# A change to a kernel

A Trainium2 kernel in raw Bass. Each change is traced through the code before it is run; then its result is given, and at the end why.

## The inputs

From the reference program:

~~~python
kernel_name = 'mk_adj_seq_d1_adj_512_87d4fe'
~~~

The reference program's inputs, by name, type and shape:

~~~text
x: float32 [8192, 512]
adj: int32 [8192, 8192]
L0_gnn_W: float32 [512, 64]
L0_gnn_a: float32 [128, 1]
L0_gnn_fc_w: float32 [512, 64]
L0_gnn_fc_b: float32 [512]
L0_gnn_ln1_g: float32 [512]
L0_gnn_ln1_b: float32 [512]
L0_gnn_ln2_g: float32 [512]
L0_gnn_ln2_b: float32 [512]
L0_gnn_fc1_w: float32 [1024, 512]
L0_gnn_fc1_b: float32 [1024]
L0_gnn_fc2_w: float32 [512, 1024]
L0_gnn_fc2_b: float32 [512]
~~~

## The kernel

This version passes the check below. Parts that the changes do not touch are left out, as marked.

~~~python
from contextlib import ExitStack
import numpy as np
import concourse.bass as bass
from concourse import mybir
ALU = mybir.AluOpType
ACT = mybir.ActivationFunctionType
AX_X = mybir.AxisListType.X
RMAX = bass.bass_isa.ReduceOp.max
F32 = mybir.dt.float32
F32R = mybir.dt.float32r
BF16 = mybir.dt.bfloat16
I32 = mybir.dt.int32
P = 128
N = 8192
D = 512
F = D // 8
HID = 2 * D
SLOPE = 0.2
EPS = 1e-5
KT = D // P
HT = HID // P
NT = N // P
BLK = 512
NB = N // BLK
TB = BLK // P
PAIR = 2
NQ = NT // PAIR
RA = 4
RM = 2
SUB = 256
NS = BLK // SUB
TS = SUB // P
GROUP_CHAIN = 2
EPI_CHAIN = 6
MLP_CHAIN = 2
FC1_AT = (0, 1, 3, 4, 5, 7, 8, 9)
GELU_AT = tuple(c + 2 for c in FC1_AT)
SPLIT_AT = tuple(c + 3 for c in FC1_AT)
FC2_AT = tuple(c + 4 for c in FC1_AT)
FC_AT = (5, 7)
X2_AT = (7, 9)
XN_AT = (8, 11)
XT_AT = (9, 12)
HI_AT = (11, 14)
LO_AT = (12, 15)
Y_AT = 15
STORE_AT = 5
# ... lines 48 to 53 stand in the diff
    with ctx:
        def sb(name, shape, dt):
            return ctx.enter_context(nc.sbuf_tensor(name, shape, dt))
        def bank(name):
            return ctx.enter_context(nc.psum_tensor(name, [P, 512], F32))
        def sem(name):
            return ctx.enter_context(nc.semaphore(name))
        wpos = sb("wpos", [P, NT, 2 * F], F32R)
        wneg = sb("wneg", [P, NT, 2 * F], F32R)
        fc1_hi = sb("fc1_hi", [P, KT, HID], F32R)
        fc1_lo = sb("fc1_lo", [P, KT, HID], F32R)
        fc2_hi = sb("fc2_hi", [P, HT, D], F32R)
        fc2_lo = sb("fc2_lo", [P, HT, D], F32R)
        mpos = sb("mpos", [P, RM, PAIR * BLK], F32R)
        mneg = sb("mneg", [P, RM, PAIR * BLK], F32R)
        h2_hi = sb("h2_hi", [P, KT, SUB], F32R)
        h2_lo = sb("h2_lo", [P, KT, SUB], F32R)
        m_hi = sb("m_hi", [P, 2, SUB], F32R)
        m_lo = sb("m_lo", [P, 2, SUB], F32R)
        fcw2 = sb("fcw2", [P, D], F32)
        ident = sb("ident", [P, P], F32)
        ones = sb("ones", [P, P], F32)
        negd = sb("negd", [P, NT], F32)
        den_pos = sb("den_pos", [P, NT, 3], BF16)
# ... lines 78 to 94 stand in the diff
        wh_all = part(26, 16).rearrange("p (t f) -> p t f", t=NT)
        full = part(0, 16).rearrange("p (t f) -> p t f", t=NT)
        sact = part(16, 2)[0:NT, 0:3 * P].rearrange("p (c n) -> p c n", c=3)
        adj_ring = part(0, 16).bitcast(I32).rearrange("p (r n) -> p r n", r=RA)
        sign_ring = part(16, 4).bitcast(BF16).rearrange("p (r n) -> p r n", r=RM)
        s_bc = part(20, 4).rearrange("p (r n) -> p r n", r=2)
        a_bc = part(24, 2)
        c_bc = part(26, 2)
        comb = part(28, 2)
        x2 = [part(30 + 4 * i, 4).rearrange("p (t n) -> p t n", t=TS) for i in range(2)]
        xn = part(38, 2)
        tmp = xn
        gl = part(40, 2).rearrange("p (r n) -> p r n", r=2)
        fcb_bc = part(42, 2)
        tail3 = part(40, 1).bitcast(BF16)[0:3, :]
        bias3 = part(44, 1).bitcast(BF16)
        ones3 = part(45, 1).bitcast(BF16)[:, 0:P]
        small = part(42, 4)
        wsb = small[:, 0:KT * F].rearrange("p (k f) -> p k f", k=KT)
        a2 = sb("a2", [F, 2], F32)
        g1 = sb("g1", [P, KT], F32)
        b1 = sb("b1", [P, KT], F32)
        g2 = sb("g2", [P, KT], F32)
        b2 = sb("b2", [P, KT], F32)
        fc1b = sb("fc1b", [P, HT], F32)
        small = small[:, KT * F:].rearrange("p (a n) -> p a n", n=NT)
        sd = small[:, 0:2, :]
        sac = small[:, 2:5, :]
        cols = small[:, 5:9, :]
        bd = small[:, 9:11, :]
        dmax = sb("dmax", [P, 2], F32)
        warm = sb("warm", [P, 2], F32)
        no_nb = sb("no_nb", [P, TB], F32)
        den1 = sb("den1", [P, TB], F32)
        rden = sb("rden", [P, TB], F32)
# ... lines 130 to 147 stand in the diff
        var1 = sem("var1")
        rstd1 = sem("rstd1")
        xn1 = sem("xn1")
        xt1 = sem("xt1")
        h1 = sem("h1")
        wht_ps = sem("wht_ps")
        wht_sb = sem("wht_sb")
        whj_ps = sem("whj_ps")
        whj_sb = sem("whj_sb")
        dmax_part = sem("dmax_part")
        dmax_all = sem("dmax_all")
        cols_set = sem("cols_set")
        exps_set = sem("exps_set")
        sact_ps = sem("sact_ps")
        sact_sb = sem("sact_sb")
        sac_out = sem("sac_out")
        mean_ps = sem("mean_ps")
        split_chain = sem("split_chain")
# ... lines 166 to 186 left out
        bias_chain = sem("bias_chain")
        bias3_made = sem("bias3_made")
# ... lines 189 to 205 left out
        y_made = sem("y_made")
        out_done = [sem("out_done0"), sem("out_done1")]
        block = ctx.enter_context(nc.Block())
        CONSTS = 10
        def has_store(ib, half):
            return not isinstance(ib, int) or 0 <= 2 * ib - 4 + half < 2 * NB - 2
        def blocks(eng, emit):
            emit(0, 0, True, ((False, False), (False, False)))
            emit(1, 1, True, ((False, True), (True, True)))
            with eng.Fori(1, NB // 2) as bi:
                emit(bi * 2, 0, True, ((True, True), (True, True)))
                emit(bi * 2 + 1, 1, True, ((True, True), (True, True)))
            emit(NB, 0, False, ((True, True), (True, True)))
# ... lines 219 to 226 stand in the diff
                             (g1[:, :], ln1_g), (b1[:, :], ln1_b), (g2[:, :], ln2_g), (b2[:, :], ln2_b),
                             (fc1b[:, :], fc1_b),
# ... lines 229 to 235 stand in the diff
                    sp.wait_ge(xin_free, g + 1)
                    sp.dma_start(xin[par], xg[bass.ds(g, 1)].rearrange("g p t n -> (g p) t n")
                                 ).then_inc(xin_in[par], 16)
            sp.wait_ge(sact_sb, 3)
            for c in range(3):
# ... lines 241 to 252 stand in the diff
                    n = 2 * ib - 3 + half
                    if attn:
                        sp.wait_ge(adj_free, ib * NQ + (q + 1))
# ... lines 256 to 261 stand in the diff
                            sp.dma_start(dst, sac_dram[k:k + 1, bass.ds(ib * BLK, BLK)]
                                         .broadcast_to([P, BLK])).then_inc(ac_in, 16)
                        sp.wait_ge(s_free, ib + 1)
                        nxt = (ib + 1) % NB
                        sp.dma_start(s_bc[:, 1 - par, :], sac_dram[0:1, bass.ds(nxt * BLK, BLK)]
                                     .broadcast_to([P, BLK])).then_inc(s_in[1 - par], 16)
                    odd = half % 2
                    if c == STORE_AT and has_store(ib, half):
                        sp.wait_ge(y_made, n * TS + TS)
                        sp.sem_inc(carrier, 1)
                        sp.dma_start(os_[bass.ds(n - 1, 1)].rearrange("n p t d -> (n p) t d"), x2[odd]
                                     ).then_inc(out_done[odd], 16)
                    if c == LOAD_AT and front:
                        if has_store(ib, half):
                            sp.wait_ge(out_done[odd], (ib - 1) * 16)
                            sp.sem_inc(carrier, 1)
                        sp.dma_start(x2[odd], xs[bass.ds(n + 1, 1)].rearrange("n p t d -> (n p) t d")
                                     ).then_inc(x_in[odd], 16)
            blocks(sp, block_sp)
            for n in range(2 * NB - 2, 2 * NB):
                sp.wait_ge(y_made, n * TS + 2 * TS)
                sp.dma_start(os_[n], x2[n % 2]).then_inc(out_done[n % 2], 16)
            for odd in range(2):
                sp.wait_ge(out_done[odd], NB * 16)
            sp.wait_ge(s_in[0], (NB // 2 + 1) * 16)
        @block.gpsimd
        def _(pool):
            pool.memset(warm[:, :], 0.0).then_inc(consts_set, 1)
# ... lines 290 to 302 stand in the diff
                    n = 2 * ib - 3 + half
# ... lines 304 to 309 stand in the diff
                                                   ).then_inc(xb_made, 1)
                        for t in range(TS):
                            if front and c == X2_AT[t]:
                                pool.wait_ge(var2, n * TS + (TS + t + 1))
                                pool.tensor_tensor(rstd[:, t:t + 1], var_eps[:, t:t + 1],
                                                   minus_half[:, t:t + 1], ALU.pow).then_inc(rstd2, 1)
                        for h in range(HT):
                            if back and c == SPLIT_AT[h]:
                                pool.wait_ge(mhi_made, n * HT + (h + 1))
                                pool.tensor_tensor(m_lo[:, h % 2, :], gl[:, h % 2, :],
                                                   m_hi[:, h % 2, :].bitcast(F32), ALU.subtract
                                                   ).then_inc(m_made, 1)
            blocks(pool, block_pool)
        @block.scalar
        def _(act):
            act.sem_inc(masks, 2 * RM)
            act.sem_inc(whj_sb, 2)
# ... lines 327 to 352 stand in the diff
            act.wait_ge(phase1_done, 1)
            def block_act(ib, par, attn, steps):
                act.activation(warm[:, 1:2], warm[:, 0:1], ACT.Gelu)
                for q in range(NQ):
                    half, c = divmod(q, HALF)
                    back, front = steps[half]
                    n = 2 * ib - 3 + half
                    if attn:
                        act.wait_ge(signed, ib * NQ + (q + 1))
                        act.wait_ge(masks_free, ib * NQ + (q + 1))
                        src = sign_ring[:, q % RM, :]
                        act.activation(mpos[:, q % RM, :], src, ACT.Relu, scale=2.0).then_inc(masks, 1)
                        act.activation(mneg[:, q % RM, :], src, ACT.Relu, scale=-2.0).then_inc(masks, 1)
                    for h in range(HT):
                        if back and c == GELU_AT[h]:
                            act.wait_ge(f_ps, n * HT + (h + 2))
                            act.wait_ge(m_made, n * HT + (h + 1))
                            act.activation(gl[:, h % 2, :], ps_f[h % 2][:, 0:SUB], ACT.Gelu,
                                           bias=fc1_bias[:, h:h + 1]).then_inc(gelu_made, 1)
                    for t in range(TS):
                        if front and c == HI_AT[t]:
                            act.wait_ge(xt2, n * TS + (TS + t + 2))
                            if t == 0:
                                act.wait_ge(f_ps, n * HT + (HT + 1))
                            act.copy(h2_hi[:, :, t * P:(t + 1) * P],
                                     ps_x[:, :].rearrange("p (k n) -> p k n", k=KT)).then_inc(h2hi_made, 1)
            blocks(act, block_act)
        @block.vector
        def _(dve):
            dve.memset(mean_wh[:, :], 0.0).then_inc(consts_set, 1)
            dve.sem_inc(xin_free, 2)
            dve.sem_inc(adj_free, RA)
# ... lines 385 to 431 stand in the diff
            dve.wait_ge(dmax_all, 1)
            dve.tensor_scalar(cols[:, 0, :], sd[:, 1, :], dmax[:, 1:2], None, ALU.subtract).then_inc(cols_set, 1)
            dve.tensor_scalar(cols[:, 1, :], sd[:, 0, :], dmax[:, 1:2], None, ALU.add).then_inc(cols_set, 1)
            dve.tensor_scalar(cols[:, 2, :], sd[:, 0, :], dmax[:, 1:2], 0.0, ALU.add, ALU.min).then_inc(cols_set, 1)
            dve.tensor_scalar(cols[:, 3, :], sd[:, 0, :], dmax[:, 1:2], 0.0, ALU.add, ALU.max).then_inc(cols_set, 1)
            dve.wait_ge(exps_set, 2)
            step = 1
# ... lines 439 to 479 stand in the diff
                return (ib - par) * 8 + 16
            def sign(ib, par, q):
                dve.wait_ge(masks, ib * (2 * NQ) + (2 * q + 2))
                for u in range(PAIR):
                    j = PAIR * q + u
                    ins = dve.tensor_scalar(sign_ring[:, q % RM, u * BLK:(u + 1) * BLK], s_bc[:, par, :],
                                            negd[:, j:j + 1], 0.5, ALU.is_ge, ALU.subtract)
                ins.then_inc(sign_made, 1)
                if q == NQ - 1:
                    dve.wait_ge(sign_made, ib * NQ + NQ)
                    dve.sem_inc(s_free, 1)
            def mask_sign(ib, q):
                k = ib * NQ + q
                dve.wait_ge(sign_made, k + 1)
                dve.wait_ge(adj_in[q % RA], ib * (16 * NQ // RA) + 16 * (q // RA + 1))
                dve.scalar_tensor_tensor(out=sign_ring[:, q % RM, :], in0=adj_ring[:, q % RA, :], scalar=0.0,
                                         in1=sign_ring[:, q % RM, :], op0=ALU.is_gt, op1=ALU.mult
                                         ).then_inc(signed, 1)
                dve.wait_ge(signed, k + 1)
                dve.sem_inc(adj_free, 1)
            def epilogue(ib, q):
                e = ib * EPI_CHAIN
                if q == 0:
# ... lines 503 to 505 left out
                    dve.tensor_tensor(comb, a_bc, ps_pos[:, :], ALU.mult).then_inc(epi_chain, 1)
                    dve.tensor_tensor(tmp, c_bc, ps_neg[:, :], ALU.mult).then_inc(epi_chain, 1)
                    dve.wait_ge(epi_chain, e + 1)
                    h = P // 2
                    dve.tensor_tensor(a_bc[0:h, :], a_bc[0:h, :], ps_den[0:h, :], ALU.mult).then_inc(den_parts, 1)
                    dve.tensor_tensor(a_bc[h:P, :], c_bc[h:P, :], ps_den[h:P, :], ALU.mult).then_inc(den_parts, 1)
                if q == 1:
                    dve.wait_ge(den_parts, ib * 2 + 2)
                    dve.sem_inc(attn_ps_free, 1)
                    dve.wait_ge(epi_chain, e + 2)
                    dve.tensor_tensor(comb, comb, tmp, ALU.add).then_inc(epi_chain, 1)
                if q == 3:
                    dve.wait_ge(den_col, ib + 1)
                    dve.tensor_scalar(no_nb[:, :], ps_x[:, 0:TB], 0.0, None, ALU.is_equal).then_inc(epi_chain, 1)
                    dve.wait_ge(epi_chain, e + 4)
                    dve.tensor_tensor(den1[:, :], no_nb[:, :], ps_x[:, 0:TB], ALU.add).then_inc(epi_chain, 1)
                    dve.wait_ge(epi_chain, e + 5)
                    dve.sem_inc(den_col_read, 1)
                    dve.reciprocal(rden[:, :], den1[:, :]).then_inc(epi_chain, 1)
                if q == 5:
# ... lines 526 to 529 left out
                    dve.scalar_tensor_tensor(out=comb, in0=c_bc, scalar=mean_wh[:, 0:1], in1=comb,
                                             op0=ALU.mult, op1=ALU.add).then_inc(comb_made, 1)
                    dve.wait_ge(comb_made, ib + 1)
                    dve.sem_inc(ac_free, 1)
            def rows_and_stats(n, half, t):
# ... lines 535 to 538 left out
                dve.scalar_tensor_tensor(out=slot, in0=ps_x[:, :], scalar=rden[:, tile:tile + 1], in1=slot,
                                         op0=ALU.mult, op1=ALU.add).then_inc(x2_made, 1)
                dve.wait_ge(x2_made, n * TS + (t + 1))
                dve.bn_stats(stats[:, t, :], slot).then_inc(mlp_chain, 1)
                dve.wait_ge(mlp_chain, c + 1)
                dve.sem_inc(carrier, 1)
                dve.bn_aggr(mv[:, t, :], stats[:, t, :]).then_inc(mlp_chain, 1)
                dve.wait_ge(mlp_chain, c + 2)
                dve.tensor_scalar(var_eps[:, t:t + 1], mv[:, t, 1:2], EPS, None, ALU.add).then_inc(var2, 1)
            def normalise(n, half, t):
                dve.wait_ge(rstd2, n * TS + (t + 1))
                dve.wait_ge(xt2, n * TS + (t + 1))
                dve.tensor_scalar(xn, x2[half][:, t, :], mv[:, t, 0:1], rstd[:, t:t + 1],
                                  ALU.subtract, ALU.mult).then_inc(xn2, 1)
            def low_half(n, t):
                dve.wait_ge(h2hi_made, n * TS + (t + 1))
                cut = slice(t * P, (t + 1) * P)
                dve.tensor_tensor(h2_lo[:, :, cut], ps_x[:, :].rearrange("p (k n) -> p k n", k=KT),
                                  h2_hi[:, :, cut].bitcast(F32), ALU.subtract).then_inc(h2_made, 1)
            def gelu_high(n, h):
                dve.wait_ge(gelu_made, n * HT + (h + 3))
                dve.wait_ge(m_free, n * HT + (h + 1))
                dve.tensor_copy(m_hi[:, h % 2, :], gl[:, h % 2, :]).then_inc(mhi_made, 1)
            def finish_rows(n, half):
                dve.wait_ge(y_ps, n + 1)
                for t in range(TS):
                    slot = x2[1 - half][:, t, :]
                    dve.tensor_tensor(slot, ps_y[t][:, :], slot, ALU.add).then_inc(y_made, 1)
            def block_dve(ib, par, attn, steps):
                if attn:
                    dve.wait_ge(s_in[par], s_loads(ib, par))
                    sign(ib, par, 0)
                for q in range(NQ):
                    half, c = divmod(q, HALF)
                    back, front = steps[half]
                    n = 2 * ib - 3 + half
                    if attn:
# ... lines 576 to 581 stand in the diff
                        if back and c == SPLIT_AT[h]:
                            gelu_high(n, h)
                    for t in range(TS):
                        if front and c == LO_AT[t]:
                            low_half(n + 1, t)
                        if front and c == X2_AT[t]:
                            rows_and_stats(n + 1, half, t)
                        if front and c == XN_AT[t]:
                            normalise(n + 1, half, t)
                    if back and c == Y_AT:
                        finish_rows(n, half)
# ... lines 593 to 641 stand in the diff
                if q == 0:
                    pe.wait_ge(attn_ps_free, ib + 1)
                r = q % RM
                for u in range(PAIR):
                    j = PAIR * q + u
                    cut = slice(u * BLK, (u + 1) * BLK)
                    pe.matmul(ps_pos[:, :], wpos[:, j, :], mpos[:, r, cut], start=(j == 0), stop=(j == NT - 1))
                    pe.matmul(ps_neg[:, :], wneg[:, j, :], mneg[:, r, cut], start=(j == 0), stop=(j == NT - 1))
                for c, (m, dw) in enumerate(((mpos, den_pos), (mneg, den_neg))):
                    for u in range(PAIR):
                        j = PAIR * q + u
                        o = 32 * (2 * c + u)
                        half = m[:, r, u * BLK:(u + 1) * BLK].bitcast(BF16)[:, 1::2]
                        ins = pe.matmul(ps_den[o:o + 3, :], dw[:, j, :], half, start=(q == 0), stop=(q == NQ - 1),
                                        tile_position=(0, o))
                ins.then_inc(masks_free, 1)
                if q == NQ - 1:
                    pe.wait_ge(masks_free, ib * NQ + (NQ + RM))
                    pe.sem_inc(attn_ps, 1)
            def denominators(ib, q):
                if q == 1:
                    pe.wait_ge(den_parts, ib * 2 + 2)
                    for t in range(TB):
                        ins = pe.matmul(ps_x[:, t:t + 1], a_bc[:, t * P:(t + 1) * P], ones[:, 0:1],
                                        start=True, stop=True)
                    ins.then_inc(den_col, 1)
                if q == 3:
                    pe.wait_ge(den_col_read, ib + 1)
                    pe.matmul(ps_x[:, :], ones[:, :], a_bc, start=True, stop=True).then_inc(den_sum, 1)
            def fc(ib, n, half, t):
# ... lines 672 to 676 left out
                if half == NS - 1 and t == TS - 1:
                    pe.wait_ge(fc_ps, n * TS + TS)
                    pe.sem_inc(comb_free, 1)
            def transpose_rows(n, t):
# ... lines 681 to 684 left out
                for k in range(KT):
                    ins = pe.transpose(ps_x[:, k * P:(k + 1) * P], xn[:, k * P:(k + 1) * P], ident[:, :])
                ins.then_inc(xt2, 1)
            def fc1(n, h):
                if h == 0:
                    pe.wait_ge(h2_made, n * TS + (TS + 1))
                pe.wait_ge(gelu_made, n * HT + (h + 1))
                cut = slice(h * P, (h + 1) * P)
                i = 0
                for wt, v in ((fc1_hi, h2_hi), (fc1_lo, h2_hi), (fc1_hi, h2_lo)):
                    for k in range(KT):
                        ins = pe.matmul(ps_f[h % 2][:, 0:SUB], wt[:, k, cut], v[:, k, :],
# ... lines 697 to 705 stand in the diff
                for t in range(TS):
                    cut = slice(t * P, (t + 1) * P)
                    for i, (m, wt) in enumerate(((m_hi, fc2_hi), (m_hi, fc2_lo), (m_lo, fc2_hi))):
                        ins = pe.matmul(ps_y[t][:, :], m[:, h % 2, cut], wt[:, h, :],
                                        start=False, stop=(h == HT - 1 and i == 2))
                ins.then_inc(m_free, 1)
                if h == HT - 1:
# ... lines 713 to 719 stand in the diff
                    back, front = steps[half]
# ... lines 721 to 729 stand in the diff
                        if front and c == XT_AT[t]:
                            transpose_rows(n + 1, t)
                        if front and c == FC_AT[t]:
                            fc(ib - 1, n + 1, half, t)
                    if attn:
                        attention(ib, q)
            blocks(pe, block_pe)
def kernel(**inputs):
    import concourse.bacc as bacc
    from concourse.bass_utils import run_bass_kernel_spmd
    nc = bacc.Bacc("TRN2", target_bir_lowering=False, num_devices=1)
    g = {k.replace("L0_gnn_", ""): np.asarray(v) for k, v in inputs.items()}
    adj = g["adj"].reshape(NB, BLK, NQ, PAIR, P).transpose(0, 2, 4, 3, 1).reshape(NB, NQ, P, PAIR * BLK)
    def columns(v):
        return v.reshape(-1, P).T
    arrays = {
        "x": g["x"], "adj_tiles": adj, "w": g["W"], "a": g["a"].reshape(2, F).T,
        "fc_wt": g["fc_w"].T, "fc_b": g["fc_b"].reshape(1, D),
        "ln1_g": columns(g["ln1_g"]), "ln1_b": columns(g["ln1_b"]),
        "ln2_g": columns(g["ln2_g"]), "ln2_b": columns(g["ln2_b"]),
        "fc1_wt": g["fc1_w"].T, "fc1_b": columns(g["fc1_b"]),
        "fc2_wt": g["fc2_w"].T, "fc2_b": g["fc2_b"].reshape(1, D),
# ... lines 752 to 756 left out
    out = nc.dram_tensor("out", (N, D), F32, kind="ExternalOutput").ap()
# ... lines 758 to 760 left out
~~~

## The check

Each version is built for the chip and then run in the instruction-level simulator with its race detector on. The run must end, and the outputs must be finite and agree with the reference within bounds. A version can fail by a data race, a semaphore race, a deadlock, NaN or inf, wrong values, a read of memory that it has not written, or a refusal by the build. The simulator fills memory that was never written with NaN and refuses most reads of bytes that still belong to an earlier tile.

## Change 1, to the kernel above

~~~diff
--- before.py
+++ after.py
@@ -48,6 +48,12 @@
 LOAD_AT = 6
 BIAS_AT = 6
 HALF = NQ // NS
+BIAS_MM_AT = 5
+FC1_PREP_AT = 7
+STAGE2_AT = 15
+FC2_PREP_AT = 16
+ROWS_AT = 24
+BIAS3_AT = 26
 def gat_layer(nc, x, adj_tiles, w, a, fc_wt, fc_b, ln1_g, ln1_b, ln2_g, ln2_b,
               fc1_wt, fc1_b, fc2_wt, fc2_b, ident_in, out):
     ctx = ExitStack()
@@ -78,17 +84,19 @@
         den_neg = sb("den_neg", [P, NT, 3], BF16)
         mean_wh = sb("mean_wh", [P, 1], F32)
         fc1_bias = sb("fc1_bias", [P, HT], F32)
-        stats = sb("stats", [P, TB, 6], F32)
-        mv = sb("mv", [P, TB, 2], F32)
+        stats_2 = sb("stats_2", [P, 2, TB, 6], F32)
+        mv_2 = sb("mv_2", [P, 2, TB, 2], F32)
+        rstd_2 = sb("rstd_2", [P, 2, TB], F32)
+        stats, mv, rstd = stats_2[:, 0], mv_2[:, 0], rstd_2[:, 0]
         var_eps = sb("var_eps", [P, TB], F32)
         minus_half = sb("minus_half", [P, TB], F32)
-        rstd = sb("rstd", [P, TB], F32)
         KIB = 256
         arena = sb("arena", [P, 46 * KIB], F32)
         def part(start, kib):
             return arena[:, start * KIB:(start + kib) * KIB]
-        stage1 = part(0, 16).rearrange("p (k n) -> p k n", k=KT)
-        stage2 = part(16, 16).rearrange("p (k n) -> p k n", k=HT)
+        stage = part(28, 16)
+        stage1 = stage.rearrange("p (k n) -> p k n", k=KT)
+        stage2 = stage.rearrange("p (k n) -> p k n", k=HT)
         xin = [part(8 * i, 8).rearrange("p (t n) -> p t n", t=TB) for i in range(2)]
         ht = part(16, 8).rearrange("p (k n) -> p k n", k=KT)
         wht = part(24, 2)
@@ -130,18 +138,24 @@
         sac_dram = nc.dram_tensor("sac_dram", (3, N), F32, kind="Internal").ap()
         banks = [bank(f"bank{i}") for i in range(8)]
         ps_t = banks[0:4]
-        ps_wht, ps_whj, ps_sd, ps_misc = banks[4:8]
+        ps_wht = banks[4:6]
+        ps_whj, ps_misc = banks[6:8]
+        ps_sd = ps_whj[:, TB * F:]
         ps_pos, ps_neg, ps_den, ps_x = banks[0:4]
         ps_f = banks[4:6]
         ps_y = banks[6:8]
         consts_in = sem("consts_in")
-        stage_in = [sem("stage1_in"), sem("stage2_in")]
+        stage1_in = sem("stage1_in")
+        stage2_in = sem("stage2_in")
+        stage1_read = sem("stage1_read")
+        stage2_read = sem("stage2_read")
+        hi_copied = sem("hi_copied")
+        full_made = sem("full_made")
         rows_in = sem("rows_in")
         carrier = sem("carrier")
         consts_set = sem("consts_set")
         prep_chain = sem("prep_chain")
         bias_mm = sem("bias_mm")
-        prep_done = sem("prep_done")
         xin_in = [sem("xin_in0"), sem("xin_in1")]
         xin_free = sem("xin_free")
         group_chain = sem("group_chain")
@@ -219,8 +233,6 @@
             emit(NB + 1, 1, False, ((True, False), (False, False)))
         @block.sync
         def _(sp):
-            sp.dma_start(stage1, fc1_wt.rearrange("(k p) n -> p k n", p=P)).then_inc(stage_in[0], 16)
-            sp.dma_start(stage2, fc2_wt.rearrange("(k p) n -> p k n", p=P)).then_inc(stage_in[1], 16)
             for dst, src in ((ident[:, :], ident_in),
                              (wsb, w.rearrange("(k p) n -> p k n", p=P)),
                              (a2[:, :], a),
@@ -229,7 +241,6 @@
                              (fcw2[0:F, :], fc_wt), (fcw2[F:P, :], fc_wt)):
                 sp.dma_start(dst, src).then_inc(consts_in, 16)
             xg = x.rearrange("(g t p) n -> g p t n", t=TB, p=P)
-            sp.wait_ge(prep_done, 1)
             with sp.Fori(0, NB // 2) as gi:
                 for par in range(2):
                     g = gi * 2 + par
@@ -241,12 +252,11 @@
                 sp.dma_start(sac_dram[c].rearrange("(t p) -> t p", p=P), sact[:, c, :]).then_inc(sac_out, 16)
             sp.wait_ge(sac_out, 48)
             sp.wait_ge(phase1_done, 1)
-            sp.dma_start(fcb_bc, fc_b.broadcast_to([P, D])).then_inc(rows_in, 16)
-            sp.dma_start(xn[0:3, :], fc2_b.broadcast_to([3, D])).then_inc(rows_in, 16)
             sp.dma_start(s_bc[:, 0, :], sac_dram[0:1, 0:BLK].broadcast_to([P, BLK])).then_inc(s_in[0], 16)
             xs = x.rearrange("(n t p) d -> n p t d", t=TS, p=P)
             os_ = out.rearrange("(n t p) d -> n p t d", t=TS, p=P)
             def block_sp(ib, par, attn, steps):
+                first = isinstance(ib, int) and ib == 0
                 for q in range(NQ):
                     half, c = divmod(q, HALF)
                     back, front = steps[half]
@@ -256,6 +266,15 @@
                         sp.dma_start(adj_ring[:, q % RA, :],
                                      adj_tiles[bass.ds(ib, 1), q].rearrange("b p n -> (b p) n")
                                      ).then_inc(adj_in[q % RA], 16)
+                    if first and q == 1:
+                        sp.dma_start(stage1, fc1_wt.rearrange("(k p) n -> p k n", p=P)).then_inc(stage1_in, 16)
+                    if first and q == STAGE2_AT:
+                        sp.wait_ge(stage1_read, 1)
+                        sp.dma_start(stage2, fc2_wt.rearrange("(k p) n -> p k n", p=P)).then_inc(stage2_in, 16)
+                    if first and q == ROWS_AT:
+                        sp.wait_ge(stage2_read, 1)
+                        sp.dma_start(fcb_bc, fc_b.broadcast_to([P, D])).then_inc(rows_in, 16)
+                        sp.dma_start(xn[0:3, :], fc2_b.broadcast_to([3, D])).then_inc(rows_in, 16)
                     if attn and q == 3 * HALF // 4:
                         sp.wait_ge(ac_free, ib + 1)
                         for k, dst in ((1, a_bc), (2, c_bc)):
@@ -290,13 +309,14 @@
             pool.memset(ones[:, :], 1.0).then_inc(consts_set, 1)
             pool.memset(minus_half[:, :], -0.5).then_inc(consts_set, 1)
             pool.wait_ge(consts_set, 4)
-            with pool.Fori(0, NB) as g:
-                pool.wait_ge(var1, g + 1)
-                pool.tensor_tensor(rstd[:, :], var_eps[:, :], minus_half[:, :], ALU.pow).then_inc(rstd1, 1)
+            with pool.Fori(0, NB // 2) as gi:
+                for par in range(2):
+                    pool.wait_ge(var1, gi * 2 + (par + 1))
+                    pool.tensor_tensor(rstd_2[:, par, :], var_eps[:, :], minus_half[:, :], ALU.pow
+                                       ).then_inc(rstd1, 1)
             pool.wait_ge(dmax_part, 1)
             pool.partition_all_reduce(dmax[:, 1:2], dmax[:, 0:1], P, RMAX).then_inc(dmax_all, 1)
             pool.wait_ge(phase1_done, 1)
-            pool.wait_ge(rows_in, 32)
             def block_pool(ib, par, attn, steps):
                 for half in range(NS):
                     back, front = steps[half]
@@ -304,6 +324,8 @@
                     odd = half % 2
                     for c in range(HALF):
                         if front and c == BIAS_AT:
+                            if isinstance(ib, int) and ib == 1:
+                                pool.wait_ge(rows_in, 32)
                             pool.wait_ge(x_in[odd], ib * 16)
                             for t in range(TS):
                                 pool.tensor_tensor(x2[odd][:, t, :], x2[odd][:, t, :], fcb_bc, ALU.add
@@ -327,26 +349,30 @@
             act.sem_inc(gelu_made, 2)
             act.wait_ge(consts_in, 16 * CONSTS)
             act.wait_ge(consts_set, 4)
-            with act.Fori(0, NB) as g:
-                for k in range(KT):
-                    act.wait_ge(xt1, g * KT + (k + 1))
-                    if k == 0:
-                        act.wait_ge(wht_ps, g + 1)
-                    act.activation(ht[:, k, :], ps_t[k][:, :], ACT.Identity, bias=b1[:, k:k + 1],
-                                   scale=g1[:, k:k + 1]).then_inc(h1, 1)
-                act.wait_ge(wht_ps, g + 2)
-                act.copy(wht[0:F, :], ps_wht[0:F, :]).then_inc(wht_sb, 1)
-                act.wait_ge(whj_ps, g + 1)
-                act.copy(wh_all[:, bass.ds(g * TB, TB), :],
-                         ps_whj[:, 0:TB * F].rearrange("p (t f) -> p t f", t=TB)).then_inc(whj_sb, 1)
-                act.copy(sd[:, :, bass.ds(g * TB, TB)],
-                         ps_sd[:, 0:2 * TB].rearrange("p (t c) -> p c t", c=2)).then_inc(whj_sb, 1)
+            with act.Fori(0, NB // 2) as gi:
+                for par in range(2):
+                    g = gi * 2 + par
+                    for k in range(KT):
+                        act.wait_ge(xt1, g * KT + (k + 1))
+                        act.activation(ht[:, k, :], ps_t[k][:, :], ACT.Identity, bias=b1[:, k:k + 1],
+                                       scale=g1[:, k:k + 1]).then_inc(h1, 1)
+                    act.wait_ge(wht_ps, g + 1)
+                    act.wait_ge(whj_ps, g + 1)
+                    act.copy(wht[0:F, :], ps_wht[par][0:F, :]).then_inc(wht_sb, 1)
+                    act.wait_ge(whj_ps, g + 2)
+                    act.copy(wh_all[:, bass.ds(g * TB, TB), :],
+                             ps_whj[:, 0:TB * F].rearrange("p (t f) -> p t f", t=TB)).then_inc(whj_sb, 1)
+                    act.copy(sd[:, :, bass.ds(g * TB, TB)],
+                             ps_sd[:, 0:2 * TB].rearrange("p (t c) -> p c t", c=2)).then_inc(whj_sb, 1)
             act.wait_ge(cols_set, 4)
             act.activation(bd[:, 0, :], cols[:, 0, :], ACT.Exp).then_inc(exps_set, 1)
             act.activation(bd[:, 1, :], cols[:, 0, :], ACT.Exp, scale=SLOPE).then_inc(exps_set, 1)
             act.activation(sac[:, 1, :], cols[:, 2, :], ACT.Exp, scale=1 - SLOPE).then_inc(exps_set, 1)
             act.activation(sac[:, 2, :], cols[:, 3, :], ACT.Exp, scale=SLOPE - 1).then_inc(exps_set, 1)
             act.copy(sac[:, 0, :], sd[:, 0, :]).then_inc(exps_set, 1)
+            for c, wdst in ((0, wpos), (1, wneg)):
+                act.wait_ge(full_made, c + 1)
+                act.copy(wdst[:, :, 0:F], full).then_inc(hi_copied, 1)
             act.wait_ge(sact_ps, 1)
             for c in range(3):
                 act.copy(sact[:, c, :], ps_misc[0:NT, c * P:(c + 1) * P]).then_inc(sact_sb, 1)
@@ -385,47 +411,39 @@
             dve.sem_inc(ac_free, 1)
             dve.sem_inc(s_free, 1)
             dve.sem_inc(m_made, 2)
+            dve.sem_inc(rstd1, 1)
             dve.sem_inc(attn_ps_free, 1)
             dve.sem_inc(y_made, TS)
             dve.sem_inc(h2_made, 1)
-            dve.wait_ge(consts_in, 16 * CONSTS)
-            dve.wait_ge(stage_in[0], 16)
-            dve.wait_ge(bias_mm, 1)
-            dve.tensor_tensor(fc1_bias[:, :], ps_misc[:, 0:HT], fc1b[:, :], ALU.add).then_inc(prep_chain, 1)
-            for k in range(KT):
-                dve.tensor_scalar(stage1[:, k, :], stage1[:, k, :], g2[:, k:k + 1], None, ALU.mult
-                                  ).then_inc(prep_chain, 1)
-            dve.wait_ge(prep_chain, 5)
-            dve.tensor_copy(fc1_hi[:, :, :], stage1).then_inc(prep_chain, 1)
-            dve.wait_ge(stage_in[1], 16)
-            dve.tensor_copy(fc2_hi[:, :, :], stage2).then_inc(prep_chain, 1)
-            dve.wait_ge(prep_chain, 7)
-            dve.tensor_tensor(fc1_lo[:, :, :], stage1, fc1_hi[:, :, :].bitcast(F32), ALU.subtract
-                              ).then_inc(prep_chain, 1)
-            dve.tensor_tensor(fc2_lo[:, :, :], stage2, fc2_hi[:, :, :].bitcast(F32), ALU.subtract
-                              ).then_inc(prep_chain, 1)
-            dve.wait_ge(prep_chain, 9)
-            dve.sem_inc(prep_done, 1)
-            with dve.Fori(0, NB // 2) as gi:
-                for par in range(2):
-                    g = gi * 2 + par
-                    base = g * GROUP_CHAIN
-                    dve.wait_ge(xin_in[par], gi * 16 + 16)
-                    for t in range(TB):
-                        ins = dve.bn_stats(stats[:, t, :], xin[par][:, t, :])
-                    ins.then_inc(group_chain, 1)
-                    dve.wait_ge(group_chain, base + 1)
-                    dve.sem_inc(carrier, 1)
-                    for t in range(TB):
-                        ins = dve.bn_aggr(mv[:, t, :], stats[:, t, :])
-                    ins.then_inc(group_chain, 1)
-                    dve.wait_ge(group_chain, base + 2)
-                    dve.tensor_scalar(var_eps[:, :], mv[:, :, 1], EPS, None, ALU.add).then_inc(var1, 1)
-                    dve.wait_ge(rstd1, g + 1)
-                    for t in range(TB):
-                        ins = dve.tensor_scalar(xin[par][:, t, :], xin[par][:, t, :], mv[:, t, 0:1],
-                                                rstd[:, t:t + 1], ALU.subtract, ALU.mult)
-                    ins.then_inc(xn1, 1)
+            def group_stats(g, gi, par):
+                base = g * GROUP_CHAIN
+                dve.wait_ge(xin_in[par], gi * 16 + 16)
+                for t in range(TB):
+                    ins = dve.bn_stats(stats_2[:, par, t, :], xin[par][:, t, :])
+                ins.then_inc(group_chain, 1)
+                dve.wait_ge(group_chain, base + 1)
+                dve.sem_inc(carrier, 1)
+                for t in range(TB):
+                    ins = dve.bn_aggr(mv_2[:, par, t, :], stats_2[:, par, t, :])
+                ins.then_inc(group_chain, 1)
+                dve.wait_ge(group_chain, base + 2)
+                dve.wait_ge(rstd1, g + 1)
+                dve.tensor_scalar(var_eps[:, :], mv_2[:, par, :, 1], EPS, None, ALU.add).then_inc(var1, 1)
+            def group_rows(g, par):
+                dve.wait_ge(rstd1, g + 2)
+                for t in range(TB):
+                    ins = dve.tensor_scalar(xin[par][:, t, :], xin[par][:, t, :], mv_2[:, par, t, 0:1],
+                                            rstd_2[:, par, t:t + 1], ALU.subtract, ALU.mult)
+                ins.then_inc(xn1, 1)
+            group_stats(0, 0, 0)
+            with dve.Fori(0, NB // 2 - 1) as gi:
+                group_stats(gi * 2 + 1, gi, 1)
+                group_rows(gi * 2, 0)
+                group_stats(gi * 2 + 2, gi + 1, 0)
+                group_rows(gi * 2 + 1, 1)
+            group_stats(NB - 1, NB // 2 - 1, 1)
+            group_rows(NB - 2, 0)
+            group_rows(NB - 1, 1)
             dve.wait_ge(whj_sb, 2 * NB + 2)
             dve.tensor_reduce(dmax[:, 0:1], sd[:, 1, :], AX_X, ALU.max).then_inc(dmax_part, 1)
             dve.tensor_scalar(negd[:, :], sd[:, 1, :], -1.0, None, ALU.mult).then_inc(split_chain, 1)
@@ -439,41 +457,66 @@
             for c, wdst, ddst in ((0, wpos, den_pos), (1, wneg, den_neg)):
                 fac = bd[:, c, :]
                 dve.tensor_tensor(full, wh_all, fac.unsqueeze(2).broadcast_to([P, NT, F]), ALU.mult
+                                  ).then_inc(full_made, 1)
+                dve.tensor_copy(ddst[:, :, 0], fac).then_inc(split_chain, 1)
+                step += 1
+                dve.wait_ge(split_chain, step)
+                dve.wait_ge(exps_set, 5)
+                dve.tensor_tensor(cols[:, 0, :], fac, ddst[:, :, 0], ALU.subtract).then_inc(split_chain, 1)
+                step += 1
+                dve.wait_ge(split_chain, step)
+                dve.tensor_copy(ddst[:, :, 1], cols[:, 0, :]).then_inc(split_chain, 1)
+                step += 1
+                dve.wait_ge(split_chain, step)
+                dve.tensor_tensor(ddst[:, :, 2], cols[:, 0, :], ddst[:, :, 1], ALU.subtract).then_inc(split_chain, 1)
+                dve.wait_ge(hi_copied, c + 1)
+                dve.tensor_tensor(wdst[:, :, F:2 * F], full, wdst[:, :, 0:F].bitcast(F32), ALU.subtract
                                   ).then_inc(split_chain, 1)
-                dve.tensor_copy(ddst[:, :, 0], fac).then_inc(split_chain, 1)
                 step += 2
                 dve.wait_ge(split_chain, step)
-                dve.tensor_copy(wdst[:, :, 0:F], full).then_inc(split_chain, 1)
-                dve.wait_ge(exps_set, 5)
-                dve.tensor_tensor(cols[:, 0, :], fac, ddst[:, :, 0], ALU.subtract).then_inc(split_chain, 1)
-                step += 2
-                dve.wait_ge(split_chain, step)
-                dve.tensor_tensor(wdst[:, :, F:2 * F], full, wdst[:, :, 0:F].bitcast(F32), ALU.subtract
-                                  ).then_inc(split_chain, 1)
-                dve.tensor_copy(ddst[:, :, 1], cols[:, 0, :]).then_inc(split_chain, 1)
-                step += 2
-                dve.wait_ge(split_chain, step)
-                dve.tensor_tensor(ddst[:, :, 2], cols[:, 0, :], ddst[:, :, 1], ALU.subtract).then_inc(split_chain, 1)
-                step += 1
             dve.wait_ge(mean_ps, 1)
-            dve.tensor_scalar(mean_wh[0:F, :], ps_wht[0:F, 0:1], 1.0 / N, None, ALU.mult).then_inc(split_chain, 1)
+            dve.tensor_scalar(mean_wh[0:F, :], ps_misc[0:F, 384:385], 1.0 / N, None, ALU.mult).then_inc(split_chain, 1)
             dve.memset(ps_den[:, :], 0.0).then_inc(split_chain, 1)
             dve.wait_ge(split_chain, step + 2)
             dve.wait_ge(sac_out, 48)
             dve.sem_inc(phase1_done, 1)
-            dve.wait_ge(rows_in, 32)
-            dve.memset(ones3, 1.0).then_inc(bias_chain, 1)
-            for p3 in range(3):
-                dve.tensor_copy(tail3, xn[0:3, :]).then_inc(bias_chain, 1)
-                dve.wait_ge(bias_chain, 1 + 3 * p3 + 1)
-                if p3 == 0:
-                    dve.tensor_scalar(bias3[0:3, :], tail3, ident[0:3, 0:1], None, ALU.mult).then_inc(bias_chain, 1)
-                else:
-                    dve.scalar_tensor_tensor(out=bias3[0:3, :], in0=tail3, scalar=ident[0:3, p3:p3 + 1],
-                                             in1=bias3[0:3, :], op0=ALU.mult, op1=ALU.add).then_inc(bias_chain, 1)
-                dve.tensor_tensor(xn[0:3, :], xn[0:3, :], tail3, ALU.subtract).then_inc(bias_chain, 1)
-                dve.wait_ge(bias_chain, 1 + 3 * p3 + 3)
-            dve.sem_inc(bias3_made, 1)
+            def prepare(q):
+                if q == FC1_PREP_AT:
+                    dve.wait_ge(bias_mm, 1)
+                    dve.tensor_tensor(fc1_bias[:, :], ps_y[0][:, 0:HT], fc1b[:, :], ALU.add).then_inc(prep_chain, 1)
+                    for k in range(KT):
+                        dve.tensor_scalar(stage1[:, k, :], stage1[:, k, :], g2[:, k:k + 1], None, ALU.mult
+                                          ).then_inc(prep_chain, 1)
+                if q == FC1_PREP_AT + 2:
+                    dve.wait_ge(prep_chain, 5)
+                    dve.tensor_copy(fc1_hi[:, :, :], stage1).then_inc(prep_chain, 1)
+                if q == FC1_PREP_AT + 4:
+                    dve.wait_ge(prep_chain, 6)
+                    dve.tensor_tensor(fc1_lo[:, :, :], stage1, fc1_hi[:, :, :].bitcast(F32), ALU.subtract
+                                      ).then_inc(stage1_read, 1)
+                if q == FC2_PREP_AT:
+                    dve.wait_ge(stage2_in, 16)
+                    dve.tensor_copy(fc2_hi[:, :, :], stage2).then_inc(prep_chain, 1)
+                if q == FC2_PREP_AT + 2:
+                    dve.wait_ge(prep_chain, 7)
+                    dve.tensor_tensor(fc2_lo[:, :, :], stage2, fc2_hi[:, :, :].bitcast(F32), ALU.subtract
+                                      ).then_inc(stage2_read, 1)
+                if q == BIAS3_AT:
+                    dve.wait_ge(rows_in, 32)
+                    dve.memset(ones3, 1.0).then_inc(bias_chain, 1)
+                    for p3 in range(3):
+                        dve.tensor_copy(tail3, xn[0:3, :]).then_inc(bias_chain, 1)
+                        dve.wait_ge(bias_chain, 1 + 3 * p3 + 1)
+                        if p3 == 0:
+                            dve.tensor_scalar(bias3[0:3, :], tail3, ident[0:3, 0:1], None, ALU.mult
+                                              ).then_inc(bias_chain, 1)
+                        else:
+                            dve.scalar_tensor_tensor(out=bias3[0:3, :], in0=tail3, scalar=ident[0:3, p3:p3 + 1],
+                                                     in1=bias3[0:3, :], op0=ALU.mult, op1=ALU.add
+                                                     ).then_inc(bias_chain, 1)
+                        dve.tensor_tensor(xn[0:3, :], xn[0:3, :], tail3, ALU.subtract).then_inc(bias_chain, 1)
+                        dve.wait_ge(bias_chain, 1 + 3 * p3 + 3)
+                    dve.sem_inc(bias3_made, 1)
             def s_loads(ib, par):
                 if isinstance(ib, int):
                     return (ib // 2 + 1) * 16
@@ -576,6 +619,8 @@
                         mask_sign(ib, q)
                         if q + 1 < NQ:
                             sign(ib, par, q + 1)
+                    if isinstance(ib, int) and ib == 0:
+                        prepare(q)
                     if steps[0][1]:
                         epilogue(ib - 1, q)
                     for h in range(HT):
@@ -593,49 +638,56 @@
             blocks(dve, block_dve)
         @block.tensor
         def _(pe):
-            pe.sem_inc(wht_ps, 1)
+            pe.sem_inc(whj_ps, 1)
+            pe.sem_inc(wht_sb, 2)
             pe.sem_inc(masks_free, RM)
             pe.sem_inc(f_ps, 1)
             pe.sem_inc(m_free, 2)
             pe.sem_inc(comb_free, 1)
             pe.sem_inc(xt2, 1)
             pe.wait_ge(consts_in, 16 * CONSTS)
-            pe.wait_ge(stage_in[0], 16)
-            for h in range(HT):
-                for k in range(KT):
-                    ins = pe.matmul(ps_misc[:, h:h + 1], stage1[:, k, h * P:(h + 1) * P], b2[:, k:k + 1],
-                                    start=(k == 0), stop=(k == KT - 1))
-            ins.then_inc(bias_mm, 1)
-            with pe.Fori(0, NB // 2) as gi:
-                for par in range(2):
-                    g = gi * 2 + par
+            def transpose_group(g, par, k):
+                if k == 0:
                     pe.wait_ge(xn1, g + 1)
-                    for k in range(KT):
-                        for t in range(TB):
-                            ins = pe.transpose(ps_t[k][:, t * P:(t + 1) * P], xin[par][:, t, k * P:(k + 1) * P],
-                                               ident[:, :])
-                        ins.then_inc(xt1, 1)
+                for t in range(TB):
+                    ins = pe.transpose(ps_t[k][:, t * P:(t + 1) * P], xin[par][:, t, k * P:(k + 1) * P],
+                                       ident[:, :])
+                ins.then_inc(xt1, 1)
+                if k == KT - 1:
                     pe.wait_ge(xt1, g * KT + KT)
                     pe.sem_inc(xin_free, 1)
-                    for k in range(KT):
-                        pe.wait_ge(h1, g * KT + (k + 1))
-                        ins = pe.matmul(ps_wht[0:F, :], wsb[:, k, :], ht[:, k, :], start=(k == 0), stop=(k == KT - 1))
-                    ins.then_inc(wht_ps, 1)
-                    pe.wait_ge(wht_sb, g + 1)
-                    pe.wait_ge(whj_sb, g * 2 + 2)
-                    for t in range(TB):
-                        pe.matmul(ps_sd[:, 2 * t:2 * t + 2], wht[0:F, t * P:(t + 1) * P], a2[:, :],
-                                  start=True, stop=True)
-                        ins = pe.transpose(ps_whj[:, t * F:(t + 1) * F], wht[0:F, t * P:(t + 1) * P],
-                                           ident[0:F, 0:F])
-                    ins.then_inc(whj_ps, 1)
+            def project(g, par, nxt):
+                pe.wait_ge(wht_sb, g + 1)
+                for k in range(KT):
+                    pe.wait_ge(h1, g * KT + (k + 1))
+                    ins = pe.matmul(ps_wht[par][0:F, :], wsb[:, k, :], ht[:, k, :],
+                                    start=(k == 0), stop=(k == KT - 1))
+                    if k == KT - 1:
+                        ins.then_inc(wht_ps, 1)
+                    if nxt:
+                        transpose_group(g + 1, 1 - par, k)
+                pe.wait_ge(wht_sb, g + 3)
+                pe.wait_ge(whj_sb, g * 2 + 2)
+                for t in range(TB):
+                    pe.matmul(ps_sd[:, 2 * t:2 * t + 2], wht[0:F, t * P:(t + 1) * P], a2[:, :],
+                              start=True, stop=True)
+                    ins = pe.transpose(ps_whj[:, t * F:(t + 1) * F], wht[0:F, t * P:(t + 1) * P],
+                                       ident[0:F, 0:F])
+                ins.then_inc(whj_ps, 1)
+            for k in range(KT):
+                transpose_group(0, 0, k)
+            with pe.Fori(0, NB // 2 - 1) as gi:
+                project(gi * 2, 0, True)
+                project(gi * 2 + 1, 1, True)
+            project(NB - 2, 0, True)
+            project(NB - 1, 1, False)
             pe.wait_ge(exps_set, 5)
             for c in range(3):
                 ins = pe.transpose(ps_misc[0:NT, c * P:(c + 1) * P], sac[:, c, :], ident[:, :])
             ins.then_inc(sact_ps, 1)
             pe.wait_ge(consts_set, 4)
             for t in range(NT):
-                ins = pe.matmul(ps_wht[0:F, 0:1], wh_all[:, t, :], ones[:, 0:1], start=(t == 0), stop=(t == NT - 1))
+                ins = pe.matmul(ps_misc[0:F, 384:385], wh_all[:, t, :], ones[:, 0:1], start=(t == 0), stop=(t == NT - 1))
             ins.then_inc(mean_ps, 1)
             def attention(ib, q):
                 pe.wait_ge(masks, ib * (2 * NQ) + (2 * q + 6))
@@ -697,9 +749,11 @@
                                         start=(i == 0), stop=(i == 3 * KT - 1))
                         i += 1
                 ins.then_inc(f_ps, 1)
-            def fc2(n, h):
+            def fc2(ib, n, h):
                 if h == 0:
                     pe.wait_ge(y_made, n * TS + TS)
+                    if isinstance(ib, int) and ib == 1:
+                        pe.wait_ge(bias3_made, 1)
                     for t in range(TS):
                         pe.matmul(ps_y[t][:, :], ones3[0:3, :], bias3[0:3, :], start=True, stop=False)
                 pe.wait_ge(m_made, n * HT + (h + 3))
@@ -713,7 +767,6 @@
                     pe.wait_ge(m_free, n * HT + (HT + 2))
                     pe.sem_inc(y_ps, 1)
             pe.wait_ge(phase1_done, 1)
-            pe.wait_ge(bias3_made, 1)
             def block_pe(ib, par, attn, steps):
                 for q in range(NQ):
                     half, c = divmod(q, HALF)
@@ -721,9 +774,16 @@
                     n = 2 * ib - 3 + half
                     for h in range(HT):
                         if back and c == FC2_AT[h]:
-                            fc2(n, h)
+                            fc2(ib, n, h)
                         if back and c == FC1_AT[h]:
                             fc1(n, h)
+                    if isinstance(ib, int) and ib == 0 and q == BIAS_MM_AT:
+                        pe.wait_ge(stage1_in, 16)
+                        for h in range(HT):
+                            for k in range(KT):
+                                ins = pe.matmul(ps_y[0][:, h:h + 1], stage1[:, k, h * P:(h + 1) * P],
+                                                b2[:, k:k + 1], start=(k == 0), stop=(k == KT - 1))
+                        ins.then_inc(bias_mm, 1)
                     if steps[0][1]:
                         denominators(ib - 1, q)
                     for t in range(TS):
~~~

### Trace

1. The diff in order.
- New step constants. `stats_2`, `mv_2` and `rstd_2` get two slots. `stage1` and `stage2` share arena KiB 28 to 44.
- Banks: `ps_wht` = 4 and 5, `ps_whj` = 6 with `ps_sd` from column 256, `ps_misc` = 7.
- Semaphores: `stage1_in`, `stage2_in`, `stage1_read`, `stage2_read`, `hi_copied` and `full_made` come; `stage_in` and `prep_done` go.
- SP: stage and row loads move into block 0 at q = 1, 15, 24; the `prep_done` wait goes.
- GpSimd: the phase 1 loop runs by parity; the `rows_in` wait moves to block 1.
- ACT: new `wht_ps`/`whj_ps` counts; it also copies `full` into `wpos`/`wneg`.
- DVE: pipelined groups, reordered split, `prepare(q)`, mean read from `ps_misc` column 384.
- PE: interleaved transposes, mean matmuls into `ps_misc`, bias matmuls into `ps_y[0]` in block 0.

2. Space. In bytes: wpos/wneg 65536, fc1 32768, fc2 32768, masks 16384, h2 8192, m 4096, fcw2 2048, ident and ones 1024, negd 256, den 768, arena 47104. The sum is 210944. The small tensors take 524 bytes, or 768 if each is padded to 32. The total is about 211712 against about 208 KiB, so it fits. `stage1` is 4×1024 floats and `stage2` 8×512, each exactly 16 KiB.

3. DVE and GpSimd in phase 1. `rstd1` starts at 1. `group_stats(0)` needs 1 and raises `var1` to 1; GpSimd raises `rstd1` to 2. `group_stats(1)` needs 2, so `var_eps` has been read; `group_rows(0)` needs 2. Could GpSimd overwrite `rstd_2[:, 0]` for group 2 under `group_rows(0)`? Its `var1` >= 3 comes from a DVE instruction after those rows, with a `group_chain` wait between. The loop covers stats 1 to 14 and rows 0 to 13; the tail does stats 15 (`xin_in[1]` >= 128, eight loads), rows 14 and 15. Every group is covered once.

4. Can the input loads block? `stats(2)` needs load 2, which needs `xin_free` >= 3, reached after `transpose_group(0)`, which needs only `rows(0)`. `rows(1)` then follows `stats(2)`. There is no cycle. The removed `prep_done` wait guarded stage data in arena 0 to 16; that data now lives at 28 to 44.

5. PE and ACT in phase 1. `wht_sb` starts at 2. `project(g)` waits g+1, meaning copy g-2 is done, which suits two banks; the second wait g+3 means copy g is done. `whj_ps` starts at 1: ACT waits g+1 before rewriting `wht` (PE finished g-1) and g+2 before reading `ps_whj`. `whj_sb` g*2+2 protects bank 6, which now holds `ps_sd` too. Is `ht` still protected without the k = 0 wait? ACT passed `wht_ps` >= g in group g-1 before starting g, so yes. Transposes of g+1 into bank k follow `h1` >= g*4+k+1, so ACT has read that bank. For g = 15, `nxt` is False and nothing extra is written.

6. Split chain. `negd` gives 1. For c = 0 the increments reach 2, 3, 4, then 5 and 6 with waits at 2, 3, 4, 6. For c = 1 they end at 11; the final wait is 13 after mean and memset. ACT reads `full` after `full_made` >= c+1, and DVE rewrites it only after `hi_copied` >= c+1 and its own step wait. `cols[:, 0]` is rewritten after `exps_set` >= 5. An ACT write to F32R occurs already in `h2_hi`. The counts agree.

7. Block 0 preparation. `stage1` is loaded at q = 1, after `phase1_done`, so `wh_all` and `small` are dead. PE waits `stage1_in` at q = 5; DVE waits `bias_mm` at q = 7, which also carries PE's `consts_in` wait in place of the deleted one. `prep_chain` reaches 5, 6, 7 as waited. `stage1_read` comes at DVE q = 11 and SP needs it at q = 15; `stage2_read` comes at q = 18 and is needed at 24; `rows_in` is issued at 24 and needed at 26. SP issues adjacency q before each wait, so DVE is never starved. `x2` loads begin in block 1, after SP's `stage2_read` wait. `ps_y[0]` is rewritten only after `bias3_made`.

8. The moved mean. PE issues:
`pe.transpose(ps_misc[0:NT, c * P:(c + 1) * P], ...)`, `ins.then_inc(sact_ps, 1)`, then `pe.wait_ge(consts_set, 4)`, then 64 times `pe.matmul(ps_misc[0:F, 384:385], ...)`.
NT = 64 and F = 64, so both use bank 7, partitions 0 to 63. ACT issues `act.wait_ge(sact_ps, 1)` and `act.copy(sact[:, c, :], ps_misc[0:NT, c * P:(c + 1) * P])`. Columns 0 to 383 and 384 are disjoint, but the Trainium skill (PSUM) states that two engines must not touch one bank and quadrant together, disjoint columns included. Formerly the mean went to bank 4.

9. Does anything order them? `consts_set` reached 4 long before. ACT's earlier waits `full_made` >= 1 and 2 come from DVE, whose earlier lines do not wait on `mean_ps`; that wait stands after the split loop. PE does not wait on `sact_sb`. So the PE writes and the ACT reads of bank 7 are unordered. Timing only makes them likely to be apart: ACT reaches the copies after two large copies and three or so large DVE operations, perhaps 20 us, while 64 fp32 matmuls with fresh weights may take a comparable span.

10. A second pair: DVE reads `ps_misc[0:F, 384:385]` after `mean_ps` and `hi_copied` >= 2, while ACT's `sact` copies start after `hi_copied` 2. `sac_out` is awaited only afterwards. The Trainium skill counts reads against reads as collisions too. This pair is also unordered.

11. Weighing. Pipeline counts, the arena reuse and the deferred preparation all hold. Bank 7 is left with unordered accesses by PE against ACT and by DVE against ACT, in the same quadrants. A check by bank order reports this on any schedule; a check by bytes alone would let it through. The forecast is a PSUM bank conflict, with moderate confidence.

Verdict before the run: it fails with a data race (chance of passing: 37 in 100).

### Result

The version failed with a data race.

~~~text
PsumBankConflict: PSUM bank conflict (core 0): Activation READ(bank7) and the earlier PE WRITE(bank7) both use PSUM bank 7, partitions 0-31, and nothing orders them: the earlier instruction is PE instruction #515 and engine Activation is only synchronized with PE instructions through #451.
Prior Instruction I-4971 :  PE Matmult out=[dt.float32@bank7_set+384:[[512, 64], [1, 1]]] in=[dt.float32@ones_set:[[128, 128], [1, 1]], dt.float32@arena_set+10688:[[11776, 128], [1, 64]]] start_tensor_calc=False stop_tensor_calc=True tile_size=(128, 64) tile_position=(0, 0)  update:S[mean_ps]++1
Current Instruction I-1368 : ACT TensorCopy wait:S[sact_ps]>=1 out=[dt.float32@arena_set+4096:[[11776, 64], [1, 128]]] in=[dt.float32@bank7_set:[[512, 64], [1, 128]]]  update:S[sact_sb]++1
~~~

## Trying a fix

Steps 8 and 9 found this: PE #515 is the last mean matmul (bank7_set+384), I-1368 the first `sact` copy, with Activation synchronized through #451 only. Returning the mean to bank 4, as `ps_wht[0]`, also ends step 10's DVE-against-ACT pair.

~~~diff
--- before.py
+++ after.py
@@ -476,5 +476,5 @@
                 dve.wait_ge(split_chain, step)
             dve.wait_ge(mean_ps, 1)
-            dve.tensor_scalar(mean_wh[0:F, :], ps_misc[0:F, 384:385], 1.0 / N, None, ALU.mult).then_inc(split_chain, 1)
+            dve.tensor_scalar(mean_wh[0:F, :], ps_wht[0][0:F, 0:1], 1.0 / N, None, ALU.mult).then_inc(split_chain, 1)
             dve.memset(ps_den[:, :], 0.0).then_inc(split_chain, 1)
             dve.wait_ge(split_chain, step + 2)
@@ -688,5 +688,5 @@
             pe.wait_ge(consts_set, 4)
             for t in range(NT):
-                ins = pe.matmul(ps_misc[0:F, 384:385], wh_all[:, t, :], ones[:, 0:1], start=(t == 0), stop=(t == NT - 1))
+                ins = pe.matmul(ps_wht[0][0:F, 0:1], wh_all[:, t, :], ones[:, 0:1], start=(t == 0), stop=(t == NT - 1))
             ins.then_inc(mean_ps, 1)
             def attention(ib, q):
~~~

PE waits for `wht_sb` >= 18 in `project(15)`, so ACT's reads of banks 4 and 5 are over before the mean matmuls. DVE reads bank 4 after `mean_ps`, and its next users follow `phase1_done`. ACT then has bank 7 to itself during the `sact` copies. No semaphore count or space total moves. The remaining risk is a second fault in the deferred block 0 preparation that the early stop hid; the traced waits make that unlikely. Chance of passing: 87 in 100.

The patched version passed the check.

The run confirms that the two moved operands are enough for this check; the patched version was not run on a chip. The patch cures the fault: ACT's copies no longer share a bank with the mean, and no wait is added. It gives up only the mean's move into `ps_misc`. The matmul and the read had to move together; neither was run alone. The printed code shows no further place to mend.

## Why change 1 failed

The rule that decides the case goes by bank and quadrant, in the check as on the chip, so disjoint columns do not help.

Before the change the same transposes and `sact` copies were safe because the mean went to bank 4, then `ps_wht`, while the copies read `ps_misc`.

A chip can be harmed too: when such accesses overlap, the skill gives `PSUM_COLLISION` and wrong reads. Whether they overlap in time here was not run.

The trace in hindsight. The forecast was right, and deciding steps 8 and 9 hold. The space total of 210944 bytes, the split chain ending at 11 and then 13, and the `prep_chain` values 5, 6 and 7 recount correctly. The time estimates in step 9, such as 20 us, are a guess and carry no weight. The result settles that the check orders by bank, the doubt left in step 11. Step 10's second pair is not in the message; by the code it is unordered, and the patched version does not have it.

To carry over. When a result moves to another PSUM bank, even to free columns, list every other engine's access to that bank and quadrant and find a wait that orders each one with the new write and the new read. A wait on a semaphore that the writing engine raised before the new write, as `sact_ps` is here, does not place the waiting engine's access after that write. A wait by the writing engine, before the new write, on a semaphore raised when the other engine's access is done does order the two.
